# First attention pipeline: the centring of the feature sums moves from VectorE to ScalarE, with new stage lags and a new VectorE order

A Trainium2 kernel in raw Bass, reviewed for correctness before it was run.

## The reference

~~~python
import numpy as np
import jax
import jax.numpy as jnp
def _softmax(x, axis=-1):
    return jax.nn.softmax(x, axis=axis)
def _gelu(x):
    return jax.nn.gelu(x, approximate=True)
def _silu(x):
    return jax.nn.silu(x)
def _sigmoid(x):
    return jax.nn.sigmoid(x)
def _layernorm(x, axis=-1, eps=1e-05):
    m = jnp.mean(x, axis=axis, keepdims=True)
    v = jnp.var(x, axis=axis, keepdims=True)
    return (x - m) / jnp.sqrt(v + eps)
def _scatter_add(tgt, idx, src, axis=0):
    return tgt.at[idx].add(src)
def _segment_sum(src, seg, n):
    return jax.ops.segment_sum(src, seg, n)
kernel_name = 'mk_recurrent_d2_jaxref_r8_6437e5'
def setup_inputs(seed: int=0):
    np.random.seed(seed)
    _w = jnp.asarray
    def _L0_attn_setup():
        import math
        import jax, jax.numpy as jnp
        import numpy as np
        HID = 256
        H = 16
        HKV = 8
        D = HID // H
        F = D
        SEQ = 256
        BATCH = 2
        THETA = 10000.0
        def _rotate_half(x):
            x1, x2 = (x[..., :x.shape[-1] // 2], x[..., x.shape[-1] // 2:])
            return jnp.concatenate((-x2, x1), axis=-1)
        def _softmax_kernel(x, R):
            n = jnp.sqrt(jnp.sum(x * x, axis=-1, keepdims=True))
            x = x / jnp.maximum(n, 1e-06)
            p = jnp.einsum('...d,ed->...e', x, R)
            feats = jnp.concatenate([jnp.sin(p), jnp.cos(p)], axis=-1)
            return feats / math.sqrt(F)
        key = jax.random.key(seed)
        ks = jax.random.split(key, 10)
        s = lambda k, shape, scale=0.02: jax.random.normal(k, shape, dtype=jnp.float32) * scale
        return {'hidden_states': jax.random.normal(ks[0], (BATCH, SEQ, HID), dtype=jnp.float32), 'Wq': s(ks[1], (HID, HID)), 'bq': s(ks[2], (HID,)), 'Wk': s(ks[3], (HKV * D, HID)), 'bk': s(ks[4], (HKV * D,)), 'Wv': s(ks[5], (HKV * D, HID)), 'bv': s(ks[6], (HKV * D,)), 'Wo': s(ks[7], (HID, HID)), 'bo': s(ks[8], (HID,)), 'rand_matrix': jax.random.normal(ks[9], (F // 2, D), dtype=jnp.float32)}
    _L0_attn_in = _L0_attn_setup()
    def _L0_ffn_setup():
        import jax, jax.numpy as jnp
        import numpy as np
        from functools import partial
        SEQ, BATCH, HIDDEN = (256, 4, 256)
        FFN = 176
        N_EXPERTS = 8
        TOP_K = 2
        EPS = 1e-20
        key = jax.random.key(seed)
        k0, k1, k2, k3 = jax.random.split(key, 4)
        x = jax.random.normal(k0, (SEQ, BATCH, HIDDEN), dtype=jnp.float32)
        wg = jax.random.normal(k1, (N_EXPERTS, HIDDEN), dtype=jnp.float32) * 0.02
        w1 = jax.random.normal(k2, (N_EXPERTS, HIDDEN, 2 * FFN), dtype=jnp.float32) * 0.02
        w2 = jax.random.normal(k3, (N_EXPERTS, FFN, HIDDEN), dtype=jnp.float32) * 0.02
        return {'x': x, 'wg': wg, 'w1': w1, 'w2': w2}
    _L0_ffn_in = _L0_ffn_setup()
    def _L1_attn_setup():
        import jax, jax.numpy as jnp
        import numpy as np
        N_HEADS = 16
        key = jax.random.key(seed)
        ks = jax.random.split(key, 9)
        B, S, D = (2, 256, 256)
        s = 0.02
        return {'X': jax.random.normal(ks[0], (B, S, D), jnp.float32), 'Wq': jax.random.normal(ks[1], (D, D), jnp.float32) * s, 'bq': jax.random.normal(ks[2], (D,), jnp.float32) * s, 'Wk': jax.random.normal(ks[3], (D, D), jnp.float32) * s, 'bk': jax.random.normal(ks[4], (D,), jnp.float32) * s, 'Wv': jax.random.normal(ks[5], (D, D), jnp.float32) * s, 'bv': jax.random.normal(ks[6], (D,), jnp.float32) * s, 'Wo': jax.random.normal(ks[7], (D, D), jnp.float32) * s, 'bo': jax.random.normal(ks[8], (D,), jnp.float32) * s}
    _L1_attn_in = _L1_attn_setup()
    def _L1_ffn_setup():
        import jax, jax.numpy as jnp
        import numpy as np
        B, S, H = (4, 128, 256)
        E, K, I, SI = (16, 4, 176, 704)
        def _silu_mul(gu, inter):
            return jax.nn.silu(gu[:, :inter]) * gu[:, inter:]
        key = jax.random.key(seed)
        ks = jax.random.split(key, 7)
        s = 0.02
        return {'hidden_states': jax.random.normal(ks[0], (B, S, H), jnp.float32), 'gate_w': jax.random.normal(ks[1], (E, H), jnp.float32) * s, 'expert_gate_up': jax.random.normal(ks[2], (E, 2 * I, H), jnp.float32) * s, 'expert_down': jax.random.normal(ks[3], (E, H, I), jnp.float32) * s, 'shared_gate_up': jax.random.normal(ks[4], (2 * SI, H), jnp.float32) * s, 'shared_down': jax.random.normal(ks[5], (H, SI), jnp.float32) * s, 'shared_gate_vec': jax.random.normal(ks[6], (1, H), jnp.float32) * s}
    _L1_ffn_in = _L1_ffn_setup()
    _d = {'L0_attn_hidden_states': _L0_attn_in['hidden_states'], 'L0_attn_Wq': _L0_attn_in['Wq'], 'L0_attn_bq': _L0_attn_in['bq'], 'L0_attn_Wk': _L0_attn_in['Wk'], 'L0_attn_bk': _L0_attn_in['bk'], 'L0_attn_Wv': _L0_attn_in['Wv'], 'L0_attn_bv': _L0_attn_in['bv'], 'L0_attn_Wo': _L0_attn_in['Wo'], 'L0_attn_bo': _L0_attn_in['bo'], 'L0_attn_rand_matrix': _L0_attn_in['rand_matrix'], 'L0_ffn_wg': _L0_ffn_in['wg'], 'L0_ffn_w1': _L0_ffn_in['w1'], 'L0_ffn_w2': _L0_ffn_in['w2'], 'L1_attn_Wq': _L1_attn_in['Wq'], 'L1_attn_bq': _L1_attn_in['bq'], 'L1_attn_Wk': _L1_attn_in['Wk'], 'L1_attn_bk': _L1_attn_in['bk'], 'L1_attn_Wv': _L1_attn_in['Wv'], 'L1_attn_bv': _L1_attn_in['bv'], 'L1_attn_Wo': _L1_attn_in['Wo'], 'L1_attn_bo': _L1_attn_in['bo'], 'L1_ffn_gate_w': _L1_ffn_in['gate_w'], 'L1_ffn_expert_gate_up': _L1_ffn_in['expert_gate_up'], 'L1_ffn_expert_down': _L1_ffn_in['expert_down'], 'L1_ffn_shared_gate_up': _L1_ffn_in['shared_gate_up'], 'L1_ffn_shared_down': _L1_ffn_in['shared_down'], 'L1_ffn_shared_gate_vec': _L1_ffn_in['shared_gate_vec']}
    _x0 = _d['L0_attn_hidden_states']
    _d['L0_attn_hidden_states'] = jax.random.normal(jax.random.fold_in(jax.random.key(seed), 1), (4, 1024, 256), dtype=_x0.dtype)
    del _x0
    return _d
def reference(L0_attn_hidden_states, L0_attn_Wq, L0_attn_bq, L0_attn_Wk, L0_attn_bk, L0_attn_Wv, L0_attn_bv, L0_attn_Wo, L0_attn_bo, L0_attn_rand_matrix, L0_ffn_wg, L0_ffn_w1, L0_ffn_w2, L1_attn_Wq, L1_attn_bq, L1_attn_Wk, L1_attn_bk, L1_attn_Wv, L1_attn_bv, L1_attn_Wo, L1_attn_bo, L1_ffn_gate_w, L1_ffn_expert_gate_up, L1_ffn_expert_down, L1_ffn_shared_gate_up, L1_ffn_shared_down, L1_ffn_shared_gate_vec):
    def _L0_attn_ref(hidden_states, Wq, bq, Wk, bk, Wv, bv, Wo, bo, rand_matrix):
        import math
        import jax, jax.numpy as jnp
        import numpy as np
        HID = 256
        H = 16
        HKV = 8
        D = HID // H
        F = D
        SEQ = 256
        BATCH = 2
        THETA = 10000.0
        def _rotate_half(x):
            x1, x2 = (x[..., :x.shape[-1] // 2], x[..., x.shape[-1] // 2:])
            return jnp.concatenate((-x2, x1), axis=-1)
        def _softmax_kernel(x, R):
            n = jnp.sqrt(jnp.sum(x * x, axis=-1, keepdims=True))
            x = x / jnp.maximum(n, 1e-06)
            p = jnp.einsum('...d,ed->...e', x, R)
            feats = jnp.concatenate([jnp.sin(p), jnp.cos(p)], axis=-1)
            return feats / math.sqrt(F)
        b, s, _ = hidden_states.shape
        q = (hidden_states @ Wq.T + bq).reshape(b, s, H, D).transpose(0, 2, 1, 3)
        k = (hidden_states @ Wk.T + bk).reshape(b, s, HKV, D).transpose(0, 2, 1, 3)
        v = (hidden_states @ Wv.T + bv).reshape(b, s, HKV, D).transpose(0, 2, 1, 3)
        inv_freq = 1.0 / THETA ** (jnp.arange(0, D, 2, dtype=jnp.float32) / D)
        freqs = jnp.arange(s, dtype=jnp.float32)[:, None] * inv_freq[None, :]
        emb = jnp.concatenate((freqs, freqs), axis=-1)
        cos = jnp.cos(emb)[None, None, :, :]
        sin = jnp.sin(emb)[None, None, :, :]
        q = q * cos + _rotate_half(q) * sin
        k = k * cos + _rotate_half(k) * sin
        rep = H // HKV
        k = jnp.repeat(k, rep, axis=1)
        v = jnp.repeat(v, rep, axis=1)
        qp = _softmax_kernel(q, rand_matrix)
        kp = _softmax_kernel(k, rand_matrix)
        kv = jnp.einsum('bhsf,bhsd->bsfd', kp, v)
        out = jnp.einsum('bhsf,bsfd->bhsd', qp, kv)
        out = out.reshape(b, s, HID)
        return out @ Wo.T + bo
    def _L0_ffn_ref(x, wg, w1, w2):
        import jax, jax.numpy as jnp
        import numpy as np
        from functools import partial
        SEQ, BATCH, HIDDEN = (256, 4, 256)
        FFN = 176
        N_EXPERTS = 8
        TOP_K = 2
        EPS = 1e-20
        S, B, H = x.shape
        T = B * S
        xt = jnp.transpose(x, (1, 0, 2)).reshape(T, H)
        logits = xt @ wg.T
        scores = jax.nn.softmax(logits, axis=-1)
        topk_w, topk_i = jax.lax.top_k(scores, TOP_K)
        topk_w = topk_w / (jnp.sum(topk_w, axis=-1, keepdims=True) + EPS)
        C = jnp.zeros((T, N_EXPERTS), dtype=xt.dtype)
        C = C.at[jnp.arange(T)[:, None], topk_i].add(topk_w)
        def step(acc, inputs):
            w1e, w2e, ce = inputs
            h = xt @ w1e
            a, b = jnp.split(h, 2, axis=-1)
            y = jax.nn.silu(a) * b @ w2e
            return (acc + ce[:, None] * y, None)
        out0 = jnp.zeros((T, H), dtype=xt.dtype)
        out, _ = jax.lax.scan(step, out0, (w1, w2, C.T))
        return jnp.transpose(out.reshape(B, S, H), (1, 0, 2))
    def _L1_attn_ref(X, Wq, bq, Wk, bk, Wv, bv, Wo, bo):
        import jax, jax.numpy as jnp
        import numpy as np
        N_HEADS = 16
        B, S, D = X.shape
        H = N_HEADS
        d_head = D // H
        scale = jnp.asarray(1.0 / np.sqrt(np.sqrt(d_head)), X.dtype)
        Q = (X @ Wq.T + bq).reshape(B, S, H, d_head) * scale
        K = (X @ Wk.T + bk).reshape(B, S, H, d_head) * scale
        V = (X @ Wv.T + bv).reshape(B, S, H, d_head)
        scores = jnp.einsum('bqhd,bkhd->bhqk', Q, K)
        causal = jnp.tril(jnp.ones((S, S), bool))
        scores = jnp.where(causal[None, None], scores, -jnp.inf)
        attn = jax.nn.softmax(scores.astype(jnp.float32), axis=-1).astype(X.dtype)
        out = jnp.einsum('bhqk,bkhd->bqhd', attn, V).reshape(B, S, D)
        return out @ Wo.T + bo
    def _L1_ffn_ref(hidden_states, gate_w, expert_gate_up, expert_down, shared_gate_up, shared_down, shared_gate_vec):
        import jax, jax.numpy as jnp
        import numpy as np
        B, S, H = (4, 128, 256)
        E, K, I, SI = (16, 4, 176, 704)
        def _silu_mul(gu, inter):
            return jax.nn.silu(gu[:, :inter]) * gu[:, inter:]
        orig_shape = hidden_states.shape
        x = hidden_states.reshape(-1, H)
        router_logits = x @ gate_w.T
        routing_probs = jax.nn.softmax(router_logits.astype(jnp.float32), axis=-1)
        topk_w, topk_idx = jax.lax.top_k(routing_probs, K)
        topk_w = topk_w / topk_w.sum(axis=-1, keepdims=True)
        topk_w = topk_w.astype(x.dtype)
        combine = (jax.nn.one_hot(topk_idx, E, dtype=x.dtype) * topk_w[..., None]).sum(1)
        shared = _silu_mul(x @ shared_gate_up.T, SI) @ shared_down.T
        shared = shared * jax.nn.sigmoid(x @ shared_gate_vec.T)
        def step(acc, ew):
            w_gu, w_d, cw = ew
            h = _silu_mul(x @ w_gu.T, I)
            return (acc + h @ w_d.T * cw[:, None], None)
        acc0 = jnp.zeros_like(x)
        sparse, _ = jax.lax.scan(step, acc0, (expert_gate_up, expert_down, combine.T))
        return (shared + sparse).reshape(orig_shape)
    x = L0_attn_hidden_states
    xn = _layernorm(x, axis=-1)
    s = _L0_attn_ref(xn, L0_attn_Wq, L0_attn_bq, L0_attn_Wk, L0_attn_bk, L0_attn_Wv, L0_attn_bv, L0_attn_Wo, L0_attn_bo, L0_attn_rand_matrix)
    g = _silu(_L0_ffn_ref(xn, L0_ffn_wg, L0_ffn_w1, L0_ffn_w2))
    x = x + s * g
    xn = _layernorm(x, axis=-1)
    s = _L1_attn_ref(xn, L1_attn_Wq, L1_attn_bq, L1_attn_Wk, L1_attn_bk, L1_attn_Wv, L1_attn_bv, L1_attn_Wo, L1_attn_bo)
    g = _silu(_L1_ffn_ref(xn, L1_ffn_gate_w, L1_ffn_expert_gate_up, L1_ffn_expert_down, L1_ffn_shared_gate_up, L1_ffn_shared_down, L1_ffn_shared_gate_vec))
    x = x + s * g
    return x
_drawn_inputs = setup_inputs
def setup_inputs(seed=0):
    import zlib
    import numpy as np
    out = dict(_drawn_inputs(seed))
    spreads = {}
    factors = {'L0_attn_Wq': 8.0,
     'L0_attn_bq': 8.0,
     'L0_attn_Wk': 8.0,
     'L0_attn_bk': 8.0,
     'L0_attn_Wv': 8.0,
     'L0_attn_bv': 8.0,
     'L0_attn_Wo': 8.0,
     'L0_attn_bo': 8.0,
     'L0_attn_rand_matrix': 8.0,
     'L0_ffn_wg': 8.0,
     'L0_ffn_w1': 8.0,
     'L0_ffn_w2': 8.0,
     'L1_attn_Wq': 8.0,
     'L1_attn_bq': 8.0,
     'L1_attn_Wk': 8.0,
     'L1_attn_Wv': 8.0,
     'L1_attn_bv': 8.0,
     'L1_attn_Wo': 8.0,
     'L1_attn_bo': 8.0,
     'L1_ffn_gate_w': 8.0,
     'L1_ffn_expert_gate_up': 8.0,
     'L1_ffn_expert_down': 8.0,
     'L1_ffn_shared_gate_up': 8.0,
     'L1_ffn_shared_down': 8.0,
     'L1_ffn_shared_gate_vec': 8.0}
    for name, (base, spread) in spreads.items():
        noise = np.random.default_rng([zlib.crc32(name.encode()), seed]).standard_normal(out[name].shape)
        drawn = base * np.exp(spread * noise) if base else spread * noise
        out[name] = jnp.asarray(drawn.astype(out[name].dtype))
    for name, factor in factors.items():
        out[name] = (out[name] * factor).astype(out[name].dtype)
    return out
~~~

## The kernel before

This version passed the check below.

Parts that the change does not touch are left out, as marked.

~~~python
from contextlib import ExitStack, contextmanager
import concourse.bass as bass
from concourse import mybir
F32 = mybir.dt.float32
F32R = mybir.dt.float32r
BF16 = mybir.dt.bfloat16
ALU = mybir.AluOpType
ACT = mybir.ActivationFunctionType
AX = mybir.AxisListType
P = 128
BATCH, SEQ, HID = 4, 1024, 256
TOKENS = BATCH * SEQ
TILES = TOKENS // P
KT = HID // P
CHUNK = 512
CHUNKS = TOKENS // CHUNK
TPC = CHUNK // P
HEADS, D = 16, 16
KV_HEADS = 8
QK_HEADS = HEADS + KV_HEADS
SHARE = -2.0 * (HEADS // KV_HEADS) / D
RF = D // 2
POS_TILES = SEQ // P
EPS = 1e-5
NEG = -1e30
ROUND = 1.5 * 2.0 ** 23
TWO_PI = 6.283185005187988
MID = 176
# ... lines 29 to 31 left out
SHARED = 704
MIDS = -(-SHARED // P)
HALF = MID // 2
WU = 2 * MID
WE = KT * WU + 2 * HID
WT = 2 * KT * P + HID
W0 = HID + 2 * KV_HEADS * D + E0
SLOTS0, SLOTS1 = TOKENS * TOP0 // P + E0 - 1, TOKENS * TOP1 // P + E1 - 1
EMPTY = [-(-s // TILES) for s in (SLOTS0, SLOTS1)]
GH = 4
GROUPS = HEADS // GH
STRIP = 32
QK_TILES = 2 * HID // P
STACK = P - 2
APART = 4
ROUNDS = GROUPS * BATCH
SPAN = SEQ // CHUNK
# ... lines 49 to 57 left out
def new_semaphore(nc, ctx, name):
    handle = ctx.enter_context(nc.semaphore(name))
# ... lines 60 to 76 left out
def tile_statistics(nc, ctx, tag, x_sb, mean_rstd):
    stats = ctx.enter_context(nc.sbuf_tensor(f"{tag}_stats", [P, 2, 6], F32))
    stats_step, aggr_step = new_semaphore(nc, ctx, f"{tag}_stats_step"), new_semaphore(nc, ctx, f"{tag}_aggr_step")
# ... lines 80 to 84 left out
def standardise(nc, tag, mean_rstd, statistics, load=None, shared=None):
    LOADS = TILES // 4
    with phase(nc, shared) as (ctx, block):
        def sem(name):
            return new_semaphore(nc, ctx, f"{tag}_{name}")
# ... lines 90 to 113 left out
def split_weights(nc, tag, pairs, loads, scale=(), shared=None):
    with phase(nc, shared) as (ctx, block):
        w_in = new_semaphore(nc, ctx, f"{tag}_w_in")
        hi_done = new_semaphore(nc, ctx, f"{tag}_hi_done")
        lo_done = new_semaphore(nc, ctx, f"{tag}_lo_done")
        scaled = new_semaphore(nc, ctx, f"{tag}_scaled")
# ... lines 120 to 124 left out
        def _(dve):
# ... lines 126 to 132 left out
            for n, (raw, hi, lo) in enumerate(pairs):
                dve.wait_ge(hi_done, n + 1)
                dve.tensor_tensor(lo, raw, hi.bitcast(F32), ALU.subtract).then_inc(lo_done, 1)
            if pairs:
                dve.wait_ge(lo_done, len(pairs))
def in_steps(eng, *stages, tiles=TILES, first=None, beside=None):
    most = max(lag for lag, _ in stages)
    first = first or POS_TILES
# ... lines 141 to 161 left out
def first_attention(nc, x_sb, rows, mean_rstd, xs_dram, logits, w_all, bias, cos, sin, rblk, ident, o_dram, shared=None):
    NQ, NQK = HEADS * D, QK_HEADS * D
    NE = E0
    with phase(nc, shared) as (ctx, block):
        def sem(name):
            return new_semaphore(nc, ctx, f"fa_{name}")
        def sb(name, shape, dt=F32):
            return ctx.enter_context(nc.sbuf_tensor(f"fa_{name}", shape, dt))
        def ps(name, shape, n):
            return [ctx.enter_context(nc.psum_tensor(f"fa_{name}{i}", shape, F32)) for i in range(n)]
        BATCHED = 4
# ... lines 173 to 176 left out
        n2, inv = sb("n2", [P, POS_TILES, QK_HEADS]), sb("inv", [P, POS_TILES, QK_HEADS])
        p_sb = sb("p_sb", [P, POS_TILES, QK_HEADS, RF])
        turns, whole = (sb(x, [P, 2, QK_HEADS, RF]) for x in ("turns", "whole"))
        apart = sb("apart", [P, 2, HEADS, KV_HEADS, RF])
        weighed = sb("weighed", [P, 2, KV_HEADS, NQ])
        ones = sb("ones", [2, P], F32R)
        b_hi, b_lo, b_two = sb("b_hi", [2, W0], F32R), sb("b_lo", [2, W0]), sb("b_two", [2, W0], F32R)
        A = sb("A", [P, 2, HEADS, KV_HEADS])
        out = sb("out", [P, 2, NQ])
        blank = sb("blank", [P, EMPTY[1] * HID])
        psT, psO = ps("psT", [P, CHUNK], 2), ps("psO", [P, CHUNK], 2)
        psQ, psV, psR, psP = (ps(x, [P, CHUNK], 1)[0] for x in ("psQ", "psV", "psR", "psP"))
        (xn_done, xT_done, hi_done, lo_done, qk_done, qk_out, v_done, v_out, logits_out, bias_part, rot_parts, rot_done, sq_done, n2_done,
         norm_done, norm_part, inv_done, rotT_done, rotT_out, p_done, p_out, turns_part, turns_done, apart_done, sine_done, sines_done, A_done, centred, weighed_done,
         sums_done, out_done, ones_done) = (sem(x) for x in (
             "xn_done", "xT_done", "hi_done", "lo_done", "qk_done", "qk_out", "v_done", "v_out", "logits_out", "bias_part", "rot_parts",
             "rot_done", "sq_done", "n2_done", "norm_done", "norm_part", "inv_done", "rotT_done", "rotT_out", "p_done", "p_out", "turns_part", "turns_done",
             "apart_done", "sine_done", "sines_done", "A_done", "centred", "weighed_done", "sums_done", "out_done", "ones_done"))
        kept, stored, emptied = [sem("kept0"), sem("kept1")], [sem("stored0"), sem("stored1")], sem("emptied")
        @block.sync
        def _(sp):
            sp.wait_ge(ones_done, 2)
            def keep(t, i, b):
                sp.wait_ge(xn_done, t + 1)
                sp.dma_start(tile_of(rows, t), xn[:, i % 2, :]).then_inc(kept[i % 2], 16)
            def empty(t, i, b):
                for xs, wide in zip(xs_dram, EMPTY):
                    sp.dma_start(xs.rearrange("(p t) n -> p t n", p=P)[:, bass.ds(t * wide, wide), :].rearrange("p t n -> p (t n)"),
                                 blank[:, 0:wide * HID]).then_inc(emptied, 16)
            def store(t, i, b):
                seq = sp.snap(b) if not isinstance(b, int) else b
                sp.wait_ge(out_done, t + 1)
                sp.dma_start(o_dram[bass.ds(seq, 1), :, i * P:(i + 1) * P, :].rearrange("b h s d -> s (b h) d"),
                             out[:, i % 2, :].rearrange("p (h d) -> p h d", d=D)).then_inc(stored[i % 2], 16)
            in_steps(sp, (0, empty), (1, keep), (13, store), first=16)
            sp.wait_ge(emptied, 32 * TILES)
            for i in range(2):
                sp.wait_ge(kept[i], 8 * TILES)
                sp.wait_ge(stored[i], 8 * TILES)
        @block.vector
        def _(dve):
            def normalise(t, i, b):
                if late(t, 2):
                    dve.wait_ge(xT_done, t - 1)
                    dve.wait_ge(kept[i % 2], (t - i % 2) * 8)
                dve.tensor_scalar(xn[:, i % 2, :], tile_of(x_sb, t), mean_rstd[:, bass.ds(t, 1), 0],
                                  mean_rstd[:, bass.ds(t, 1), 1], ALU.subtract, ALU.mult).then_inc(xn_done, 1)
            def low_half(t, i, b):
                dve.wait_ge(hi_done, t + 1)
                dve.tensor_tensor(st_lo[:, i % 2, :], psT[i % 2][:, 0:HID], st_hi[:, i % 2, :].bitcast(F32), ALU.subtract)\
                   .then_inc(lo_done, 1)
            def square_norm(t, i, b):
                dve.wait_ge(sq_done, t + 1)
                dve.tensor_reduce(n2[:, i, :], sq[:, i % 2, :].rearrange("p (h d) -> p h d", d=D), AX.X, ALU.add)\
                   .then_inc(n2_done, 1)
            def bounded_norm(t, i, b):
                if i % BATCHED == BATCHED - 1:
                    n = inv[:, i - BATCHED + 1:i + 1, :]
                    dve.wait_ge(norm_done, t + 1)
                    dve.tensor_scalar(n, n, 1e-6, None, ALU.max).then_inc(norm_part, BATCHED)
            def inverse_norm(t, i, b):
                if i % BATCHED == BATCHED - 1:
                    n = inv[:, i - BATCHED + 1:i + 1, :]
                    dve.wait_ge(norm_part, t + 1)
                    dve.reciprocal(n, n).then_inc(inv_done, BATCHED)
            def in_turns(t, i, b):
                dve.wait_ge(p_out, t + 1)
                dve.wait_ge(inv_done, t + 1)
                if late(t, 2):
                    dve.wait_ge(apart_done, t - 1)
                i3 = inv[:, i, :].unsqueeze(2).broadcast_to([P, QK_HEADS, RF])
                dve.scalar_tensor_tensor(turns[:, i % 2, :, :], p_sb[:, i, :, :], 0.15915494309189535, i3, ALU.mult, ALU.mult)\
                   .then_inc(turns_part, 1)
            def whole_turns(t, i, b):
                dve.wait_ge(turns_part, t * 2 + 1)
                dve.tensor_scalar(whole[:, i % 2, :, :], turns[:, i % 2, :, :], ROUND, ROUND, ALU.add, ALU.subtract)\
                   .then_inc(turns_part, 1)
            def fraction(t, i, b):
                dve.wait_ge(turns_part, t * 2 + 2)
                a = turns[:, i % 2, :, :]
                dve.tensor_tensor(a, a, whole[:, i % 2, :, :], ALU.subtract).then_inc(turns_done, 1)
            def differences(t, i, b):
                dve.wait_ge(turns_done, t + 1)
                if late(t, 2):
                    dve.wait_ge(A_done, t - 1)
                q4 = turns[:, i % 2, 0:HEADS, :].unsqueeze(2).broadcast_to([P, HEADS, KV_HEADS, RF])
                k4 = turns[:, i % 2, HEADS:QK_HEADS, :].unsqueeze(1).broadcast_to([P, HEADS, KV_HEADS, RF])
                dve.tensor_tensor(apart[:, i % 2, :, :, :], q4, k4, ALU.subtract).then_inc(apart_done, 1)
            def sine_sums(t, i, b):
                dve.wait_ge(sines_done, t + 1)
                if late(t, 2):
                    dve.wait_ge(weighed_done, t - 1)
                dve.tensor_reduce(A[:, i % 2, :, :], apart[:, i % 2, :, :, :], AX.X, ALU.add).then_inc(A_done, 1)
            def centre(t, i, b):
                dve.wait_ge(A_done, t + 1)
                dve.tensor_scalar(A[:, i % 2, :, :], A[:, i % 2, :, :], RF / 2.0, None, ALU.subtract).then_inc(centred, 1)
            def weigh(t, i, b):
                dve.wait_ge(centred, t + 1)
                dve.wait_ge(v_out, t + 1)
                if late(t, 2):
                    dve.wait_ge(sums_done, t - 1)
                v4 = tile_of(v, t).rearrange("p (g d) -> p g d", d=D).unsqueeze(2).broadcast_to([P, KV_HEADS, HEADS, D])
                a4 = A[:, i % 2, :, :].rearrange("p h g -> p g h").unsqueeze(3).broadcast_to([P, KV_HEADS, HEADS, D])
                dve.tensor_tensor(weighed[:, i % 2, :, :].rearrange("p g (h d) -> p g h d", d=D), a4, v4, ALU.mult)                   .then_inc(weighed_done, 1)
            s = Steps(dve, bias_part)
            s.link(dve.tensor_copy(b_hi[:, :], bias[:, :]))
            s.link(dve.tensor_tensor(b_lo[:, :], bias[:, :], b_hi[:, :].bitcast(F32), ALU.subtract))
            s.link(dve.tensor_scalar(b_lo[:, :], b_lo[:, :], ident[0:2, 1:2], None, ALU.mult))
            s.link(dve.scalar_tensor_tensor(b_two[:, :], b_hi[:, :].bitcast(F32), ident[0:2, 0:1], b_lo[:, :], ALU.mult, ALU.add))
            in_steps(dve, (1, low_half), (4, bounded_norm), (10, sine_sums), (4, inverse_norm), (0, normalise), (7, in_turns),
                     (10, centre), (7, whole_turns), (10, weigh), (7, fraction), (2, square_norm), (8, differences), first=16)
        @block.scalar
        def _(act):
            def high_half(t, i, b):
                act.wait_ge(xT_done, t + 1)
                if late(t, 2):
                    act.wait_ge(v_done, t - 1)
                act.activation(st_hi[:, i % 2, :], psT[i % 2][:, 0:HID], ACT.Copy).then_inc(hi_done, 1)
            def keep_logits(t, i, b):
                act.wait_ge(v_done, t + 1)
                act.activation(tile_of(logits, t), psV[:, KV_HEADS * D:KV_HEADS * D + NE], ACT.Copy).then_inc(logits_out, 1)
            def take_qkv(t, i, b):
                act.wait_ge(qk_done, t + 1)
                if late(t, 2):
# ... lines 301 to 304 left out
                act.activation(sq[:, i % 2, :], psQ[:, 0:NQK], ACT.Square).then_inc(sq_done, 1)
            def take_v(t, i, b):
                act.wait_ge(v_done, t + 1)
                act.activation(tile_of(v, t), psV[:, 0:KV_HEADS * D], ACT.Copy).then_inc(v_out, 1)
            def keep_rotT(t, i, b):
                act.wait_ge(rotT_done, t + 1)
                if late(t, 2):
                    act.wait_ge(p_done, t - 1)
                act.activation(rotT[:, i % 2, :], psR[:, 0:NQK], ACT.Copy).then_inc(rotT_out, 1)
            def keep_p(t, i, b):
                act.wait_ge(p_done, t + 1)
                if late(t, POS_TILES):
                    act.wait_ge(turns_done, t - (POS_TILES - 1))
                act.activation(p_sb[:, i, :, :].rearrange("p h f -> p (h f)"), psP[:, 0:QK_HEADS * RF], ACT.Copy).then_inc(p_out, 1)
            def norm(t, i, b):
                if i % BATCHED == BATCHED - 1:
                    some = slice(i - BATCHED + 1, i + 1)
# ... lines 322 to 324 left out
                    act.activation(inv[:, some, :], n2[:, some, :], ACT.Sqrt).then_inc(norm_done, BATCHED)
            def sines(t, i, b):
                s = apart[:, i % 2, :, :, :]
                act.wait_ge(apart_done, t + 1)
                act.activation(s, s, ACT.Sin, scale=TWO_PI / 2).then_inc(sine_done, 1)
            def squares(t, i, b):
                s = apart[:, i % 2, :, :, :]
                act.wait_ge(sine_done, t + 1)
                act.activation(s, s, ACT.Square).then_inc(sines_done, 1)
            def take_out(t, i, b):
                act.wait_ge(sums_done, t + 1)
                if late(t, 2):
                    act.wait_ge(stored[i % 2], (t - i % 2) * 8)
                act.activation(out[:, i % 2, :], psO[i % 2][:, 0:NQ], ACT.Copy).then_inc(out_done, 1)
            in_steps(act, (0, high_half), (1, take_qkv), (9, sines), (1, take_v), (1, keep_logits), (2, keep_rotT), (12, take_out),
                     (9, squares), (3, keep_p), (3, norm), first=16)
        @block.gpsimd
        def _(pool):
            def rotate(t, i, b):
                pool.wait_ge(qk_out, t + 1)
                if late(t, 2):
                    pool.wait_ge(rotT_done, t - 1)
                q3, a3, b3 = (x[:, i % 2, :].rearrange("p (h d) -> p h d", d=D) for x in (qk, rot_a, rot_b))
                cos_i = cos[:, i, :].unsqueeze(1).broadcast_to([P, QK_HEADS, D])
                pool.tensor_tensor(a3, q3, cos_i, ALU.mult).then_inc(rot_parts, 1)
                for half in range(2):
                    sin_i = sin[:, i, half * RF:half * RF + RF].unsqueeze(1).broadcast_to([P, QK_HEADS, RF])
                    other = (1 - half) * RF
                    pool.tensor_tensor(b3[:, :, half * RF:half * RF + RF], q3[:, :, other:other + RF], sin_i, ALU.mult)\
                        .then_inc(rot_parts, 1)
                pool.wait_ge(rot_parts, t * 3 + 3)
                pool.tensor_tensor(rot[:, i % 2, :], rot_a[:, i % 2, :], rot_b[:, i % 2, :], ALU.add).then_inc(rot_done, 1)
            pool.memset(ones[:].bitcast(F32), 1.0).then_inc(ones_done, 1)
            pool.memset(blank[:, :], 0.0).then_inc(ones_done, 1)
            in_steps(pool, (1, rotate), first=16)
        @block.tensor
        def _(pe):
            def transpose(t, i, b):
                pe.wait_ge(xn_done, t + 1)
                if late(t, 2):
                    pe.wait_ge(lo_done, t - 1)
                for k in range(KT):
                    ins = pe.transpose(psT[i % 2][:, k * P:(k + 1) * P], xn[:, i % 2, k * P:(k + 1) * P], ident[:])
                ins.then_inc(xT_done, 1)
            def project(t, i, b):
                pe.wait_ge(lo_done, t + 1)
                x = [lambda k: st_hi[:, i % 2, k * P:(k + 1) * P], lambda k: st_lo[:, i % 2, k * P:(k + 1) * P]]
# ... lines 372 to 381 left out
            def transpose_rotated(t, i, b):
# ... lines 383 to 387 left out
                ins.then_inc(rotT_done, 1)
            def random_projection(t, i, b):
                pe.wait_ge(rotT_out, t + 1)
                if late(t, 1):
                    pe.wait_ge(p_out, t)
                for k in range(NQK // P):
                    ins = pe.matmul(psP[:, k * 64:(k + 1) * 64], rotT[:, i % 2, k * P:(k + 1) * P], rblk[:],
                                    start=k == 0, stop=True, skip_group_check=True)
                ins.then_inc(p_done, 1)
            pe.wait_ge(bias_part, 4)
            pe.wait_ge(ones_done, 2)
            def sum_groups(t, i, b):
                pe.wait_ge(weighed_done, t + 1)
                if late(t, 2):
                    pe.wait_ge(out_done, t - 1)
                for g in range(KV_HEADS):
                    ins = pe.matmul(psO[i % 2][:, 0:NQ], ident[:], weighed[:, i % 2, g, :], start=g == 0, stop=g == KV_HEADS - 1)
                ins.then_inc(sums_done, 1)
            in_steps(pe, (1, project), (0, transpose), (2, transpose_rotated), (11, sum_groups), (3, random_projection), first=16)
def route(nc, tag, logits, E, TOP, guard, NT, before, every, tile_ids, pos, wts, te, sig=None, shared=None, arena=None, psR=None):
    T = TILES
    with phase(nc, shared) as (ctx, block):
        def sem(name):
            return new_semaphore(nc, ctx, f"{tag}_{name}")
        def sb(name, shape, dt=F32):
            return ctx.enter_context(nc.sbuf_tensor(f"{tag}_{name}", shape, dt))
        if arena is None:
            left, used, cum = (sb(x, [P, T, E]) for x in ("left", "used", "cum"))
# ... lines 416 to 426 left out
        if psR is None:
            psR = ctx.enter_context(nc.psum_tensor(f"{tag}_psR", [P, CHUNK], F32))
# ... lines 429 to 437 left out
        def _(dve):
            s = Steps(dve, steps)
            s.link(dve.tensor_reduce(top[:, :], logits[:, :, 0:E], AX.X, ALU.max))
            dve.tensor_tensor(left[:, :, :], logits[:, :, 0:E], over(top[:, :]), ALU.subtract).then_inc(shifted, 1)
            dve.wait_ge(exp_done, 1)
            s.link(dve.tensor_reduce(total[:, :], left[:, :, :], AX.X, ALU.add))
# ... lines 444 to 474 left out
            s.link(dve.tensor_scalar(need[:, :], psR[:, E:2 * E], 1.0 / P, None, ALU.mult))
            s.link(dve.tensor_scalar(whole[:, :], need[:, :], ROUND, ROUND, ALU.add, ALU.subtract))
            s.link(dve.tensor_tensor(more[:, :], need[:, :], whole[:, :], ALU.is_gt))
            s.link(dve.tensor_tensor(need[:, :], whole[:, :], more[:, :], ALU.add))
# ... lines 479 to 481 left out
            while d < E:
# ... lines 483 to 485 left out
                d *= 2
            s.link(dve.tensor_tensor(base[:, :], ends[:, :], need[:, :], ALU.subtract))
            s.link(dve.scalar_tensor_tensor(base[:, :], base[:, :], float(P), psR[:, 0:E], ALU.mult, ALU.add))
            s.link(dve.tensor_tensor(cum[:, :, :], cum[:, :, :], used[:, :, :], ALU.subtract))
# ... lines 490 to 527 left out
def sparse_experts(nc, tag, E, NT, te, w_hi, w_lo, xs_dram, ys_dram, ident, shared=None):
    XR, YR = 4, 4
    with phase(nc, shared) as (ctx, block):
        def sem(name):
            return new_semaphore(nc, ctx, f"{tag}_{name}")
        def sb(name, shape, dt=F32):
            return ctx.enter_context(nc.sbuf_tensor(f"{tag}_{name}", shape, dt))
        def ps(name):
            return [ctx.enter_context(nc.psum_tensor(f"{tag}_{name}{i}", [P, CHUNK], F32)) for i in range(2)]
# ... lines 537 to 546 left out
        def _(sp):
            def load(t, i, b):
# ... lines 549 to 551 left out
                sp.dma_start(xs[:, i % XR, :], xs_dram.rearrange("(t p) n -> t p n", p=P)[bass.ds(row, 1)]
                             .rearrange("a p n -> p (a n)")).then_inc(x_in[i % XR], 16)
            def store(t, i, b):
                row = sp.snap(t) if not isinstance(t, int) else t
                sp.wait_ge(y_out, t + 1)
# ... lines 557 to 655 left out
def project_beside_experts(nc, tag, o_tile, s_dram, wo_dram, bo_dram, w_dram, E, NT, te, w_hi, w_lo, xs_dram, ys_dram, ident):
    XR, YR, RAW, OB, SB = 4, 4, 2, 2, 4
    LAG, PAIR = 2, TILES // E
    FIRST = POS_TILES * -(-(E + 2) // POS_TILES)
    def projected(n):
        return range(PAIR * n, PAIR * (n + 1)) if 0 <= n < E else ()
    with phase(nc) as (ctx, block):
        def sem(name):
            return new_semaphore(nc, ctx, f"{tag}_{name}")
        def sb(name, shape, dt=F32):
            return ctx.enter_context(nc.sbuf_tensor(f"{tag}_{name}", shape, dt))
        def ps(name):
            return [ctx.enter_context(nc.psum_tensor(f"{tag}_{name}{i}", [P, CHUNK], F32)) for i in range(2)]
# ... lines 669 to 691 left out
        def _(sp):
            def load(t, i, b):
# ... lines 694 to 696 left out
                sp.dma_start(xs[:, i % XR, :], xs_dram.rearrange("(t p) n -> t p n", p=P)[bass.ds(row, 1)]
                             .rearrange("a p n -> p (a n)")).then_inc(x_in[i % XR], 16)
            def store(t, i, b):
                row = sp.snap(t) if not isinstance(t, int) else t
                sp.wait_ge(y_out, t + 1)
# ... lines 702 to 720 left out
        def _(pe):
# ... lines 722 to 731 left out
            def transpose_o(t):
# ... lines 733 to 737 left out
                ins.then_inc(oT_done, 1)
            def project(t):
                at = place_Y["o", t]
                pe.wait_ge(oT_out, t + 1)
# ... lines 742 to 796 left out
        def _(act):
# ... lines 798 to 807 left out
            def h_high(t, i, b):
# ... lines 809 to 811 left out
                act.activation(h_hi[:, i % 2, :], psH[i % 2][0:HALF, 0:2 * P], ACT.Copy).then_inc(hhi_done, 1)
            def keep(t):
                act.wait_ge(s_out, t + 1)
                act.dma_start(s_dram[t], s_sb[:, t % SB, :]).then_inc(kept[t % SB], 16)
# ... lines 816 to 830 left out
        def _(dve):
# ... lines 832 to 851 left out
            def beside(n):
# ... lines 853 to 857 left out
                if n < E:
                    dve.wait_ge(hiw_done, n + 1)
                    dve.tensor_tensor(w_lo[:, n, :], raw[:, n % RAW, :], w_hi[:, n, :].bitcast(F32), ALU.subtract).then_inc(low_done, 1)
            dve.wait_ge(bo_in, 16)
            in_steps(dve, (LAG, x_low), (LAG + 1, gated), (LAG + 2, h_low), (LAG + 3, take), tiles=NT, first=FIRST, beside=beside)
# ... lines 863 to 865 left out
def gate_and_project(nc, y_dram, pos, wts, got, x_sb, s_sb, x1_dram, mean_rstd, logits, w_qk, w_vr, bias_qk, bias_v, ident,
                     qk_dram, v_dram, xt_dram, shared=None):
    BUFS, RING, KEPT = 4, 3, 8
    R, BASE, QK_LAG = len(got), 10, 5
    assert BUFS == TPC == QK_TILES and R == BUFS
    NV = HID + RW1
    with phase(nc, shared) as (ctx, block):
        def sem(name):
            return new_semaphore(nc, ctx, f"gp_{name}")
        def sb(name, shape, dt=F32):
            return ctx.enter_context(nc.sbuf_tensor(f"gp_{name}", shape, dt))
        def ps(name, shape, n):
            return [ctx.enter_context(nc.psum_tensor(f"gp_{name}{i}", shape, F32)) for i in range(n)]
# ... lines 879 to 914 left out
        def _(dve):
# ... lines 916 to 928 left out
            def inverse_root(t):
                if t % TPC == TPC - 1:
                    some = mean_rstd[:, t - TPC + 1:t + 1, 1]
                    dve.wait_ge(root_done, t // TPC + 1)
                    dve.reciprocal(some, some).then_inc(rstd_done, 1)
            def normalise(t):
                dve.wait_ge(rstd_done, t // TPC + 1)
                dve.wait_ge(x1_stored[t % KEPT], 16 * (t // KEPT + 1))
                dve.tensor_scalar(x_sb[:, t, :], x_sb[:, t, :], mean_rstd[:, t, 0:1], mean_rstd[:, t, 1:2], ALU.subtract, ALU.mult)\
                   .then_inc(xn_done, 1)
            def low_half(t):
                dve.wait_ge(hi_done, t + 1)
                dve.tensor_tensor(columns(XT_lo, t), psT[t % 2][:].rearrange("p (k n) -> p k n", k=KT),
                                  columns(XT_hi, t).bitcast(F32), ALU.subtract).then_inc(lo_done, 1)
            def values(t):
                dve.wait_ge(v_done, t + 1)
# ... lines 945 to 948 left out
            def qk_low_half(k):
# ... lines 950 to 953 left out
                dve.scalar_tensor_tensor(qk_lo[:, m, :], psK[m][:], bias_qk[:, m:m + 1], qk_hi[:, m, :].bitcast(F32),
                                         ALU.add, ALU.subtract).then_inc(qklo_out, 1)
            dve.wait_ge(pads_done, 2 * BUFS)
            steps((7, inverse_root), (BASE, normalise), (BASE + 1, low_half), (2, combine), (BASE + 2, values), (5, residual),
                  (BASE + QK_LAG + 1, qk_low_half))
        @block.scalar
        def _(act):
# ... lines 961 to 968 left out
            def root(t):
                if t % TPC == TPC - 1:
                    some = mean_rstd[:, t - TPC + 1:t + 1, 1]
                    act.wait_ge(eps_done, t // TPC + 1)
                    act.activation(some, some, ACT.Sqrt).then_inc(root_done, 1)
            def keep_logits(t):
                act.wait_ge(v_done, t + 1)
                act.wait_ge(v_out, t + 1)
                act.activation(logits[:, t, :], psV[t % 2][:, HID:NV], ACT.Copy).then_inc(logits_out, 1)
            def high_half(t):
                act.wait_ge(xT_done, t + 1)
                g = t // TPC
# ... lines 981 to 984 left out
            def qk_high_half(k):
                m = k % BUFS
                act.wait_ge(qk_done, k + 1)
                if k >= BUFS:
                    act.wait_ge(qk_stored[m], k // BUFS * 32)
                act.activation(qk_hi[:, m, :], psK[m][:], ACT.Identity, bias=bias_qk[:, m:m + 1]).then_inc(qkhi_out, 1)
            steps((2, first), (3, gate), (6, root), (BASE + 2, keep_logits), (BASE, high_half), (BASE + QK_LAG, qk_high_half))
        @block.tensor
# ... lines 993 to 1017 left out
        def _(sp):
            def keep(t):
                sp.wait_ge(sum_done, t + 1)
                sp.dma_start(x1_dram[t], x_sb[:, t, :]).then_inc(x1_stored[t % KEPT], 16)
# ... lines 1022 to 1047 left out
def shared_and_gate(nc, tag, w_dram, xt_dram, y_dram, pos, wts, got, sig, x_dram, s_dram, out_dram, shared=None):
    NM = MIDS
    with phase(nc, shared) as (ctx, block):
        def sem(name):
            return new_semaphore(nc, ctx, f"{tag}_{name}")
        def sb(name, shape, dt=F32):
            return ctx.enter_context(nc.sbuf_tensor(f"{tag}_{name}", shape, dt))
        RAW, R = 6, len(got)
# ... lines 1056 to 1063 left out
        psG, psU = ([ctx.enter_context(nc.psum_tensor(f"{tag}_{n}{i}", [P, CHUNK], F32)) for i in range(2)] for n in ("psG", "psU"))
        psY = [ctx.enter_context(nc.psum_tensor(f"{tag}_psY{i}", [P, TPC, HID], F32)) for i in range(2)]
# ... lines 1066 to 1072 left out
        N = CHUNKS * NM
        AHEAD = [list(range(3))] + [[j + 2] if j + 2 < NM else [] for j in range(1, NM)]
        @block.sync
        def _(sp):
# ... lines 1077 to 1084 left out
            def residual(t):
# ... lines 1086 to 1088 left out
                for src, dst in ((x_dram, xt), (s_dram, stt)):
                    sp.dma_start(dst[:, g % 2, q, :], src[t]).then_inc(g_in[g % 2][q], 16)
            def store(t):
                g, q = divmod(t, TPC)
                sp.wait_ge(sum_done, t + 1)
# ... lines 1094 to 1156 left out
        def _(dve):
            def weights(w):
                dve.wait_ge(hiw_done, w + 1)
                dve.tensor_tensor(w_lo[:, w, :], raw[:, w, :], w_hi[:, w, :].bitcast(F32), ALU.subtract).then_inc(low_done, 1)
            def gated(g, j):
                n, b = g * NM + j, (g * NM + j) % 2
                dve.wait_ge(silu_done, n + 1)
                dve.tensor_tensor(h[:, b, :], h[:, b, :], psU[b][:, :], ALU.mult).then_inc(h_done, 1)
            def low(g, j):
                n, b = g * NM + j, (g * NM + j) % 2
                dve.wait_ge(hi_done, n + 1)
                if n >= 2:
                    dve.wait_ge(down_done, n - 1)
                dve.tensor_tensor(h_lo[:, b, :], h[:, b, :], h_hi[:, b, :].bitcast(F32), ALU.subtract).then_inc(lo_done, 1)
            def parts(t):
                dve.wait_ge(first_done, t + 1)
# ... lines 1173 to 1240 left out
def causal_attention(nc, qk_dram, v_dram, ident, mask_qk, ident_b, m_dram, ao_dram, pos, rows, xs_dram, sent, routing):
    SLOTS = 3
    with phase(nc) as (ctx, block):
        def sem(name):
            return new_semaphore(nc, ctx, f"ca_{name}")
        def sb(name, shape, dt=F32):
            return ctx.enter_context(nc.sbuf_tensor(f"ca_{name}", shape, dt))
        QS, KS = sb("QS", [P, SLOTS, GH, SEQ], F32R), sb("KS", [P, SLOTS, GH, SEQ], F32R)
        one_rows = sb("one_rows", [2, CHUNK])
        VA = sb("VA", [P, SLOTS, POS_TILES, GH * STRIP])
        PT = sb("PT", [P, 2, GH, CHUNK])
# ... lines 1252 to 1254 left out
        NU = len(units)
        steps = [(c, kt, max(kt * P - c * CHUNK, 0)) for c in range(SPAN) for kt in range((c + 1) * TPC)]
        NS = len(steps)
        cut_steps = [s for s, (c, kt, _) in enumerate(steps) if kt * P >= c * CHUNK]
        WHOLE, FIRST = 7, NU * 7 // 16
        ORDER = "0u1u2u3uv"
# ... lines 1261 to 1266 left out
        NR = GH * POS_TILES
        m_f, m_hi, m_lo = sb("m_f", [NR, P]), sb("m_hi", [NR, P], F32R), sb("m_lo", [NR, P], F32R)
        OT = sb("OT", [P, CHUNK])
# ... lines 1270 to 1272 left out
        psM = [ctx.enter_context(nc.psum_tensor(f"ca_psM{i}", [P, CHUNK], F32)) for i in range(SLOTS)]
        psS = [ctx.enter_context(nc.psum_tensor(f"ca_psS{i}", [P, CHUNK], F32)) for i in range(SLOTS)]
        psO = ctx.enter_context(nc.psum_tensor("ca_psO", [P, CHUNK], F32))
        psX = ctx.enter_context(nc.psum_tensor("ca_psX", [P, CHUNK], F32))
# ... lines 1277 to 1283 left out
        LOADS = 5
# ... lines 1285 to 1294 left out
        def _(sp):
# ... lines 1296 to 1318 left out
            for n in range(SLOTS):
# ... lines 1320 to 1324 left out
                sp.dma_start(KS[STACK:P, n, :, :].rearrange("r h (c n) -> r (h c) n", n=CHUNK).bitcast(F32),
                             one_rows[:, :].unsqueeze(1).broadcast_to([2, GH * SPAN, CHUNK])).then_inc(ones_done, 16)
            maxima_rows(0, 0)
            def beside(n, slot, last=False):
# ... lines 1329 to 1367 left out
        def _(dve):
# ... lines 1369 to 1376 left out
            def whole(n):
# ... lines 1378 to 1389 left out
                dve.wait_ge(mhi_done, n + 1)
                dve.tensor_tensor(m_lo[:, :], m_f[:, :], m_hi[:, :].bitcast(F32), ALU.subtract).then_inc(mlo_done, 1)
            def slot_of_last(n):
                dve.wait_ge(s_done, (n - 1) * (GH * NS) + 1)
# ... lines 1394 to 1443 left out
        def _(pe):
# ... lines 1445 to 1540 left out
            pe.wait_ge(masked, 2)
            pe.wait_ge(ones_done, 16 * SLOTS)
            rounds(pe, both, front, back)
def project_out(nc, tag, o_tile, keep, s_dram, ident, wo_dram, bo_dram, scale, E, w_dram, w_hi, w_lo, shared=None):
    with phase(nc, shared) as (ctx, block):
        def sem(name):
            return new_semaphore(nc, ctx, f"{tag}_{name}")
        def sb(name, shape):
            return ctx.enter_context(nc.sbuf_tensor(f"{tag}_{name}", shape, F32))
        BUFS, RAW = 4, 2
        APART = TILES // E
# ... lines 1552 to 1557 left out
        psT = [ctx.enter_context(nc.psum_tensor(f"{tag}_psT{i}", [P, HID], F32)) for i in range(2)]
        psS = [ctx.enter_context(nc.psum_tensor(f"{tag}_psS{i}", [P, HID], F32)) for i in range(2)]
# ... lines 1560 to 1586 left out
        def _(pe):
            def transpose(t, i, b):
# ... lines 1589 to 1593 left out
                ins.then_inc(oT_done, 1)
            def project(t, i, b):
                pe.wait_ge(oT_out, t + 1)
                if late(t, 2):
# ... lines 1598 to 1604 left out
        def _(act):
# ... lines 1606 to 1610 left out
            def high(t, i, b):
# ... lines 1612 to 1616 left out
                act.activation(w_hi[:, bass.ds(e, 1), :].rearrange("p a n -> p (a n)"), raw[:, r, :], ACT.Copy).then_inc(hiw_done, 1)
            def store(t, i, b):
                row = act.snap(t) if not isinstance(t, int) else t
                act.wait_ge(s_out, t + 1)
# ... lines 1621 to 1629 left out
        def _(dve):
# ... lines 1631 to 1636 left out
            def low(t, i, b):
# ... lines 1638 to 1643 left out
                dve.tensor_tensor(w_lo[:, one, :].rearrange("p a n -> p (a n)"), raw[:, r, :],
                                  w_hi[:, one, :].rearrange("p a n -> p (a n)").bitcast(F32), ALU.subtract).then_inc(low_done, 1)
            dve.wait_ge(bo_in, 16)
            in_steps(dve, (1, add_bias), (0, low))
            dve.wait_ge(low_done, E)
def build(nc, a, out):
    x_v = a["x"].rearrange("(t p) n -> t p n", p=P)
    out_v = out.rearrange("b (t p) n -> (b t) p n", p=P)
    def dram(name, shape):
        return nc.dram_tensor(name, shape, F32, kind="Internal").ap()
# ... lines 1654 to 1663 left out
    with ExitStack() as top:
        def sb(ctx, name, shape, dt=F32):
            return ctx.enter_context(nc.sbuf_tensor(name, shape, dt))
# ... lines 1667 to 1671 left out
        sent = [[new_semaphore(nc, top, f"sent{n}_{i}") for i in range(8)] for n in range(2)]
        got = [[new_semaphore(nc, top, f"got{n}_{i}") for i in range(4 + 4 * n)] for n in range(2)]
        def row(ap):
            return ap.rearrange("(a n) -> a n", a=1)
        with ExitStack() as held:
# ... lines 1677 to 1681 left out
            with ExitStack() as first:
                s0 = sb(first, "s0", [P, TILES, HID])
                with ExitStack() as c2:
# ... lines 1685 to 1701 left out
                    w_hi, w_lo = (c2.enter_context(t) for t in (nc.sbuf_tensor("ffn0_hi", [P, E0, WE], F32R),
                                                                nc.sbuf_tensor("ffn0_lo", [P, E0, WE], F32R)))
# ... lines 1704 to 1739 left out
def masks(nc, ident_b, mask_qk, shared=None):
    with phase(nc, shared) as (ctx, block):
        filled = new_semaphore(nc, ctx, "mk_filled")
        done = new_semaphore(nc, ctx, "mk_done")
# ... lines 1744 to 1755 left out
def kernel(**inputs):
# ... lines 1757 to 1803 left out
    aps = {k: nc.dram_tensor(f"in_{k}", v.shape, mybir.dt.from_np(v.dtype), kind="ExternalInput").ap() for k, v in a.items()}
    out = nc.dram_tensor("out_0", (BATCH, SEQ, HID), F32, kind="ExternalOutput").ap()
# ... lines 1806 to 1809 left out
~~~

## The change

The subtraction of RF / 2 from the summed squared sines is taken off the busy Vector engine. It now runs on the Scalar engine as an Identity activation with a per-partition bias of -4, which GpSimd fills once at the start. Weighing, group sums, output copy and store each run one step later to leave room for the round trip. The Vector stages are reordered so that work other engines wait for comes first in each step.

~~~diff
--- before.py
+++ after.py
@@ -182,8 +182,9 @@
         ones = sb("ones", [2, P], F32R)
         b_hi, b_lo, b_two = sb("b_hi", [2, W0], F32R), sb("b_lo", [2, W0]), sb("b_two", [2, W0], F32R)
         A = sb("A", [P, 2, HEADS, KV_HEADS])
         out = sb("out", [P, 2, NQ])
+        minus = sb("minus", [P, 1])
         blank = sb("blank", [P, EMPTY[1] * HID])
         psT, psO = ps("psT", [P, CHUNK], 2), ps("psO", [P, CHUNK], 2)
         psQ, psV, psR, psP = (ps(x, [P, CHUNK], 1)[0] for x in ("psQ", "psV", "psR", "psP"))
         (xn_done, xT_done, hi_done, lo_done, qk_done, qk_out, v_done, v_out, logits_out, bias_part, rot_parts, rot_done, sq_done, n2_done,
@@ -194,9 +195,9 @@
              "apart_done", "sine_done", "sines_done", "A_done", "centred", "weighed_done", "sums_done", "out_done", "ones_done"))
         kept, stored, emptied = [sem("kept0"), sem("kept1")], [sem("stored0"), sem("stored1")], sem("emptied")
         @block.sync
         def _(sp):
-            sp.wait_ge(ones_done, 2)
+            sp.wait_ge(ones_done, 3)
             def keep(t, i, b):
                 sp.wait_ge(xn_done, t + 1)
                 sp.dma_start(tile_of(rows, t), xn[:, i % 2, :]).then_inc(kept[i % 2], 16)
             def empty(t, i, b):
@@ -207,9 +208,9 @@
                 seq = sp.snap(b) if not isinstance(b, int) else b
                 sp.wait_ge(out_done, t + 1)
                 sp.dma_start(o_dram[bass.ds(seq, 1), :, i * P:(i + 1) * P, :].rearrange("b h s d -> s (b h) d"),
                              out[:, i % 2, :].rearrange("p (h d) -> p h d", d=D)).then_inc(stored[i % 2], 16)
-            in_steps(sp, (0, empty), (1, keep), (13, store), first=16)
+            in_steps(sp, (0, empty), (1, keep), (14, store), first=16)
             sp.wait_ge(emptied, 32 * TILES)
             for i in range(2):
                 sp.wait_ge(kept[i], 8 * TILES)
                 sp.wait_ge(stored[i], 8 * TILES)
@@ -266,11 +267,8 @@
                 dve.wait_ge(sines_done, t + 1)
                 if late(t, 2):
                     dve.wait_ge(weighed_done, t - 1)
                 dve.tensor_reduce(A[:, i % 2, :, :], apart[:, i % 2, :, :, :], AX.X, ALU.add).then_inc(A_done, 1)
-            def centre(t, i, b):
-                dve.wait_ge(A_done, t + 1)
-                dve.tensor_scalar(A[:, i % 2, :, :], A[:, i % 2, :, :], RF / 2.0, None, ALU.subtract).then_inc(centred, 1)
             def weigh(t, i, b):
                 dve.wait_ge(centred, t + 1)
                 dve.wait_ge(v_out, t + 1)
                 if late(t, 2):
@@ -282,10 +280,10 @@
             s.link(dve.tensor_copy(b_hi[:, :], bias[:, :]))
             s.link(dve.tensor_tensor(b_lo[:, :], bias[:, :], b_hi[:, :].bitcast(F32), ALU.subtract))
             s.link(dve.tensor_scalar(b_lo[:, :], b_lo[:, :], ident[0:2, 1:2], None, ALU.mult))
             s.link(dve.scalar_tensor_tensor(b_two[:, :], b_hi[:, :].bitcast(F32), ident[0:2, 0:1], b_lo[:, :], ALU.mult, ALU.add))
-            in_steps(dve, (1, low_half), (4, bounded_norm), (10, sine_sums), (4, inverse_norm), (0, normalise), (7, in_turns),
-                     (10, centre), (7, whole_turns), (10, weigh), (7, fraction), (2, square_norm), (8, differences), first=16)
+            in_steps(dve, (0, normalise), (1, low_half), (2, square_norm), (11, weigh), (4, bounded_norm), (4, inverse_norm),
+                     (7, in_turns), (7, whole_turns), (7, fraction), (10, sine_sums), (8, differences), first=16)
         @block.scalar
         def _(act):
             def high_half(t, i, b):
                 act.wait_ge(xT_done, t + 1)
@@ -330,15 +328,19 @@
             def squares(t, i, b):
                 s = apart[:, i % 2, :, :, :]
                 act.wait_ge(sine_done, t + 1)
                 act.activation(s, s, ACT.Square).then_inc(sines_done, 1)
+            def centre(t, i, b):
+                act.wait_ge(A_done, t + 1)
+                act.activation(A[:, i % 2, :, :], A[:, i % 2, :, :], ACT.Identity, bias=minus[:, 0:1]).then_inc(centred, 1)
             def take_out(t, i, b):
                 act.wait_ge(sums_done, t + 1)
                 if late(t, 2):
                     act.wait_ge(stored[i % 2], (t - i % 2) * 8)
                 act.activation(out[:, i % 2, :], psO[i % 2][:, 0:NQ], ACT.Copy).then_inc(out_done, 1)
-            in_steps(act, (0, high_half), (1, take_qkv), (9, sines), (1, take_v), (1, keep_logits), (2, keep_rotT), (12, take_out),
-                     (9, squares), (3, keep_p), (3, norm), first=16)
+            act.wait_ge(ones_done, 3)
+            in_steps(act, (11, centre), (0, high_half), (1, take_qkv), (9, sines), (1, take_v), (1, keep_logits), (2, keep_rotT),
+                     (13, take_out), (9, squares), (3, keep_p), (3, norm), first=16)
         @block.gpsimd
         def _(pool):
             def rotate(t, i, b):
                 pool.wait_ge(qk_out, t + 1)
@@ -355,8 +357,9 @@
                 pool.wait_ge(rot_parts, t * 3 + 3)
                 pool.tensor_tensor(rot[:, i % 2, :], rot_a[:, i % 2, :], rot_b[:, i % 2, :], ALU.add).then_inc(rot_done, 1)
             pool.memset(ones[:].bitcast(F32), 1.0).then_inc(ones_done, 1)
             pool.memset(blank[:, :], 0.0).then_inc(ones_done, 1)
+            pool.memset(minus[:, :], -RF / 2.0).then_inc(ones_done, 1)
             in_steps(pool, (1, rotate), first=16)
         @block.tensor
         def _(pe):
             def transpose(t, i, b):
@@ -394,17 +397,17 @@
                     ins = pe.matmul(psP[:, k * 64:(k + 1) * 64], rotT[:, i % 2, k * P:(k + 1) * P], rblk[:],
                                     start=k == 0, stop=True, skip_group_check=True)
                 ins.then_inc(p_done, 1)
             pe.wait_ge(bias_part, 4)
-            pe.wait_ge(ones_done, 2)
+            pe.wait_ge(ones_done, 3)
             def sum_groups(t, i, b):
                 pe.wait_ge(weighed_done, t + 1)
                 if late(t, 2):
                     pe.wait_ge(out_done, t - 1)
                 for g in range(KV_HEADS):
                     ins = pe.matmul(psO[i % 2][:, 0:NQ], ident[:], weighed[:, i % 2, g, :], start=g == 0, stop=g == KV_HEADS - 1)
                 ins.then_inc(sums_done, 1)
-            in_steps(pe, (1, project), (0, transpose), (2, transpose_rotated), (11, sum_groups), (3, random_projection), first=16)
+            in_steps(pe, (1, project), (0, transpose), (2, transpose_rotated), (12, sum_groups), (3, random_projection), first=16)
 def route(nc, tag, logits, E, TOP, guard, NT, before, every, tile_ids, pos, wts, te, sig=None, shared=None, arena=None, psR=None):
     T = TILES
     with phase(nc, shared) as (ctx, block):
         def sem(name):
~~~

## The check

The check is the build for the chip, then a run in the instruction-level simulator with its race detector on. The run must end, and the outputs must be finite and agree with the reference within bounds. The ways it can end:

A. it passes
B. a data race: two accesses to the same memory (SBUF, PSUM or DRAM) that nothing orders, a PSUM bank conflict among them
C. a semaphore race: a wait that different increments can meet, or an increment or clear that is not ordered with a wait and can change what the wait sees
D. deadlock or hang: instructions wait on each other for ever, whether the build finds the cycle, the simulator stops, or the run times out
E. NaN or inf turns up in an output or on the way
F. wrong values: finite, but they differ from the reference by more than the check allows
G. a read of memory that was never written or still holds another tile's data, or an access out of bounds
H. the build refuses the kernel: no space, an operand or instruction that the hardware rules do not allow, or a check of the builder such as low-precision accumulation
I. the chip stops the program with an error

## The review, before the run

Stage `f` with lag L handles tile t in step t + L. The risks are a cross-engine cycle, a lost ordering on `A`, and counts that were only partly updated.

**Ordering on `A` (two slots).**
- `sine_sums(t)` writes on DVE, `centre(t)` rewrites in place on ACT, and `weigh(t)` reads on DVE.
- `act.wait_ge(A_done, t + 1)` orders the first pair. `dve.wait_ge(centred, t + 1)` orders the second.
- Reuse: `sine_sums(t)` waits `weighed_done >= t - 1`, so `weigh(t-2)` is finished. `centre(t)` inherits that through `A_done`. Closed.
- `centred` and `A_done` each have one incrementing engine and one increment per tile.

**Deadlock, the least trusted place.** DVE and ACT now wait on each other inside one step.
- DVE step s runs `normalise(s)`, `low_half(s-1)`, `square_norm(s-2)`, then `weigh(s-11)`. That last needs `centre(s-11)`, the first ACT stage of step s.
- That `centre` needs `sine_sums(s-11)` from DVE step s-1, plus the end of ACT step s-1.
- ACT `high_half(s)` needs PE `transpose(s)`. PE has `project(s-1)` ahead of it, which needs `low_half(s-1)`; the transpose itself needs `normalise(s)`. Both precede `weigh` on DVE, and neither needs ACT step s.
- PE `sum_groups(s-12)` needs `weigh(s-12)` from DVE step s-1 and `take_out(s-14)` from ACT step s-1. `random_projection(s-3)` follows it and feeds `keep_p(s-3)` in ACT step s.
- `take_out(s-13)` needs `sum_groups(s-13)` from PE step s-1 and `store(s-15)` from SP step s-1. `store(s-14)` needs `take_out(s-14)` from ACT step s-1.
- `sine_sums(s-10)` needs `squares(s-10)` from ACT step s-1. `differences(s-8)` needs `A_done >= s-9`, given by `sine_sums(s-10)` earlier in the same DVE step.
- Every edge points to an earlier step or an earlier place in the same step, so there is no cycle.

**Reordered DVE stages.**
- `inverse_norm(s-4)` still precedes `in_turns(s-7)`. The `inverse_norm` of tiles 0 to 3 and the `in_turns` of tile 0 both fall in step 7, and `inv_done` has reached 4.
- `turns_part` still rises by two per tile, in the order of the waits `t * 2 + 1` and `t * 2 + 2`.
- `square_norm` now precedes `bounded_norm` in a step. The norm that last read the reused `n2` row was acknowledged by a `bounded_norm` at least three steps earlier.
- `xn`, `st_lo`, `turns`, `whole` and `apart` keep waits that do not depend on stage order.

**Other buffers.**
- `weighed`: `weigh(t)` waits `sums_done >= t - 1`.
- `psO`: `sum_groups` waits `out_done >= t - 1`.
- `out`: `take_out(t)` waits `stored[i % 2] >= (t - i % 2) * 8`, so one store per slot is in flight.
- `v` is indexed by absolute tile with no reuse wait in `take_v`, so one more step of lag should not matter.
- No PSUM bank gains a new accessor: `centre` touches SBUF only.

**Counts.** `ones_done` has three increments, all from Pool. SP, PE and the new ACT wait all use 3, so `minus` is written before ACT reads it. DVE does not read it.

**Loop bounds.** The largest lag is 14 and `first=16`, so a rolled trip starts no lower than tile 2, which suits every `late(t, 2)`. `(j - 14) // 8` is -2 or -1 for j in 0..7, the same batch offsets that lag 13 gives. The body of `in_steps` is not shown; this is the main remaining uncertainty.

**Build.** `minus` costs four bytes per partition, and no semaphore or PSUM bank is added. Identity with a `[P, 1]` bias AP already appears in `qk_high_half`. The Trainium skill's ScalarE page gives the activation as func(scale * in + bias), with the bias allowed as a per-partition operand.

**Numerics.** `-RF / 2.0` is -4.0, exact. Scale defaults to one, so one rounding of A - 4 remains, as before. Nothing is read unwritten.

Chances: A 93%, B 2%, C 1%, D 2%, E 0.3%, F 0.7%, G 0.3%, H 0.5%, I 0.2%.

Forecast: A

## The result

The version passed the check. It also gave the right result on a Trainium2 chip.

## Which parts matter

Each of these was run through the same check:

- the change without its part at lines 198 to 211 (from `sp.wait_ge(ones_done, 2)`) of the kernel before: passed the check
- the change without its part at lines 270 to 287 (from `def centre(t, i, b):`) of the kernel before: failed with a data race ("RaceCondition: Single-core race (core 0) / READ(fa_A) without proper synchronization with prior op WRITE(fa_A) which is DVE instruction #117, but this READ is only synchronized with DVE instructions through #115. / Prior Instruction I-747 : DVE TensorScalarPtr wait:S[fa_A_done]>=1 out=[dt.float32@fa_A_set:[[256, 128], [1, 128]]] in=[dt.float32@fa_A_set:[[256, 128], [1, 128]], 4] op0=AluOpType.subtract reverse0=False op1=AluOpType.bypass reverse1=False apply_transpose=False is_tensor_scalar_addr=False is_scalar_tensor_tensor=False is_tensor_tensor_scan=Fa")
- the change without its part at lines 339 to 359 (from `in_steps(act, (0, high_half), (1, take_qkv), (9, sines), (1, take_v), `) of the kernel before: deadlocked ("DeadlockException: Deadlock detected! / simulate(): machine quiescent with 20 timeline(s) still parked — deadlock: /   core 0 I-1551: parked on SemWait { wait: SyncWait { sync_type: semaphore, id: 146, ant_name: Some("fa_xT_done"), wait_mode: sem_ge_imm, wait_value: Some(1), wait_reg: None }, receive_overhead_ns: 8 }")

## Why

**Ordering on `A`.** `sine_sums` writes a slot on DVE, `centre` rewrites it on ACT, and `weigh` reads it on DVE.
- `act.wait_ge(A_done, t + 1)` orders the first pair and `dve.wait_ge(centred, t + 1)` the second.
- The slot comes free through `dve.wait_ge(weighed_done, t - 1)` in `sine_sums`.

The run that kept the old DVE lines (270 to 287) shows how tight this is. There DVE still centres at lag 10 while ACT centres too. Both wait only on `A_done`, so nothing orders the two.

The detector reported a `READ(fa_A)` against a DVE write with `op0=AluOpType.subtract` and `wait:S[fa_A_done]>=1`. By `t + 1` that is DVE's `centre` of tile 0. The text printed does not name the reader. ACT's `centre` is the access in the code that fits. Each tile's slot would also have had 4 subtracted twice, with `weigh` free to read after the first, and `centred` would have risen twice per tile. The race came first.

**The constant and its count.** Pool raises `ones_done` three times: for `ones`, `blank` and `minus`. The ACT line `act.wait_ge(ones_done, 3)` puts the fill before the first read of `minus`.

The run without lines 339 to 359 lost the fill of `minus`, the ACT wait and the call of `centre`. `ones_done` then stops at 2.
- In code order the holder, PE, has `pe.wait_ge(ones_done, 3)` in front of its `in_steps`.
- The waiter, ACT, has `high_half` as the first stage of the old list, in step 0.
- ACT therefore waits for `fa_xT_done` at 1, which only PE's `transpose` of tile 0 raises, and PE never reaches it.

DVE's `normalise` of tile 2 also waits for 1, but DVE stops earlier, in `low_half` of tile 0. With no caller of `centre`, `centred` would never rise either. But that alone would stop DVE only in `weigh` of tile 0, in step 11, long after `fa_xT_done` reached 1, so the printed line points to the count.

**SP edits.** The run without lines 198 to 211 passed, with SP waiting for 2 and storing at lag 13.
- SP reads `blank`, the second fill, and never `minus`.
- `sp.wait_ge(out_done, t + 1)` orders each store whatever the lag.

These edits are consistent with the rest but not needed to pass the check.

**The round trip DVE, ACT, DVE.** `weigh` of tile s-11 in DVE step s needs ACT's first stage of step s. That stage needs `sine_sums` of tile s-11, which is in DVE step s-1, and the end of ACT step s-1. ACT's `high_half` of tile s needs `normalise` and, through PE's `project`, `low_half`. Both now stand ahead of `weigh`. Every wait shown points back.

Two slips would have closed a cycle through DVE's own order (neither was run):
- `weigh` at lag 10 in its new place would wait for a sum that DVE makes later in the same step.
- `differences` ahead of `sine_sums` would do the same through `dve.wait_ge(A_done, t - 1)`, for tile 2 in step 10.

**Values.** `-RF / 2.0` is exactly -4. An Identity activation with that bias and default scale gives A - 4, as the subtraction did.

**Not settled.** No run separates the DVE reorder from the new lags. The body of `in_steps` is not printed. No timing is shown, so whether the move saved time is open.

## On a chip

The version also gave the right result on a Trainium2 chip, so the simulator pass leaves little open about values. The Trainium skill's page on ScalarE's activation LUTs says that cheap functions such as identity appear in every table set, so `centre` should need no table switch of its own; nothing shown measures that or the time gained.

## The review in hindsight

The forecast was right. The deciding step was the trace of one step across DVE, ACT, PE and SP, which ended with "Every edge points to an earlier step or an earlier place in the same step, so there is no cycle." It covered the place where the new dependency could have closed a loop.

Two other lines are borne out by the runs. "`ones_done` has three increments, all from Pool" is the count that breaks when the part holding the third fill is left out. The ordering on `A` is what the detector reported once DVE kept its own `centre`.

One limit was stated openly: "The body of `in_steps` is not shown; this is the main remaining uncertainty." That is fair, as those lines are left out above. The review listed all three waits on `ones_done` together and did not say that SP never reads `minus`. The run with SP's old wait passed, so SP's wait is not needed to guard the new constant. ACT's own wait guards it, and PE's wait for 3 also puts the fill before ACT's first `centre`, through `xT_done`. This does not touch the forecast.

## What to carry to other kernels

When a stage moves from one engine to another, check that the old copy and its place in the step list are gone. The run that kept both copies of `centre` raced on the buffer, because both waited only on the producer. When a start-up semaphore's target is raised, count its increments: two increments against a wait for three stopped the whole pipeline, and the line printed was a wait on another semaphore. Then place each new cross-engine wait by step and by position within the step, and confirm that what it needs comes earlier.
